# Sorted expert tail of a fused adaLN attention and MoE kernel: full-width zero-padded second down-projection chunk, grouped scatters with staged offsets, early input pool, later weight load

A Trainium2 kernel in Tile, reviewed for correctness before it was run.

## The reference

~~~python
import numpy as np
import jax
import jax.numpy as jnp
def _softmax(x, axis=-1):
    return jax.nn.softmax(x, axis=axis)
def _gelu(x):
    return jax.nn.gelu(x, approximate=True)
def _silu(x):
    return jax.nn.silu(x)
def _sigmoid(x):
    return jax.nn.sigmoid(x)
def _layernorm(x, axis=-1, eps=1e-05):
    m = jnp.mean(x, axis=axis, keepdims=True)
    v = jnp.var(x, axis=axis, keepdims=True)
    return (x - m) / jnp.sqrt(v + eps)
def _scatter_add(tgt, idx, src, axis=0):
    return tgt.at[idx].add(src)
def _segment_sum(src, seg, n):
    return jax.ops.segment_sum(src, seg, n)
kernel_name = 'mk_adaln_d1_jaxref_r8_efa4a6'
def setup_inputs(seed: int=0):
    np.random.seed(seed)
    _w = jnp.asarray
    def _L0_attn_setup():
        import jax, jax.numpy as jnp
        import numpy as np
        HEADS = 16
        DIM_HEAD = 128
        SCALE = 16.0
        EPS = 1e-05
        def _layernorm(x, g):
            mu = jnp.mean(x, axis=-1, keepdims=True)
            var = jnp.mean((x - mu) ** 2, axis=-1, keepdims=True)
            return (x - mu) * jax.lax.rsqrt(var + EPS) * g
        def _l2norm(t):
            return t * jax.lax.rsqrt(jnp.sum(t * t, axis=-1, keepdims=True) + 1e-12)
        key = jax.random.key(seed)
        ks = jax.random.split(key, 5)
        B, N, dim = (2, 256, 256)
        hidden = HEADS * DIM_HEAD
        x = jax.random.normal(ks[0], (B, N, dim), dtype=jnp.float32)
        g_norm = jnp.ones((dim,), dtype=jnp.float32)
        Wq = jax.random.normal(ks[1], (dim, hidden), dtype=jnp.float32) * dim ** (-0.5)
        Wkv = jax.random.normal(ks[2], (dim, 2 * DIM_HEAD), dtype=jnp.float32) * dim ** (-0.5)
        Wout = jax.random.normal(ks[3], (hidden, dim), dtype=jnp.float32) * hidden ** (-0.5)
        g_out = jnp.ones((dim,), dtype=jnp.float32)
        return {'x': x, 'g_norm': g_norm, 'Wq': Wq, 'Wkv': Wkv, 'Wout': Wout, 'g_out': g_out}
    _L0_attn_in = _L0_attn_setup()
    def _L0_ffn_setup():
        import jax, jax.numpy as jnp
        import numpy as np
        H = 256
        I = 176
        E = 8
        K = 2
        B, S = (4, 256)
        def _moe(x, router_w, w1, w2):
            b, s, h = x.shape
            xf = x.reshape(-1, h)
            T = xf.shape[0]
            logits = xf @ router_w.T
            topk_vals, topk_idx = jax.lax.top_k(logits, K)
            topk_w = jax.nn.softmax(topk_vals, axis=-1)
            exp_id = topk_idx.reshape(-1)
            exp_w = topk_w.reshape(-1)
            order = jnp.argsort(exp_id)
            x_sorted = xf[order // K]
            counts = jnp.bincount(exp_id, length=E).astype(jnp.int32)
            y1 = jax.lax.ragged_dot(x_sorted, jnp.swapaxes(w1, 1, 2), counts)
            gate, up = jnp.split(y1, 2, axis=-1)
            y_act = jax.nn.silu(gate) * up
            y2 = jax.lax.ragged_dot(y_act, jnp.swapaxes(w2, 1, 2), counts)
            inv = jnp.argsort(order)
            y_pairs = y2[inv] * exp_w[:, None]
            y = y_pairs.reshape(T, K, h).sum(axis=1)
            return y.reshape(b, s, h)
        key = jax.random.key(seed)
        k1, k2, k3, k4 = jax.random.split(key, 4)
        x = jax.random.normal(k1, (B, S, H), dtype=jnp.float32)
        router_w = jax.random.normal(k2, (E, H), dtype=jnp.float32) * 0.02
        w1 = jax.random.normal(k3, (E, 2 * I, H), dtype=jnp.float32) * 0.02
        w2 = jax.random.normal(k4, (E, H, I), dtype=jnp.float32) * 0.02
        return {'x': x, 'router_w': router_w, 'w1': w1, 'w2': w2}
    _L0_ffn_in = _L0_ffn_setup()
    _L0_c = _w((lambda *s: np.random.randn(*s).astype(np.float32) * 0.05)(2, 256))
    _L0_wmod = _w((lambda *s: np.random.randn(*s).astype(np.float32) * 0.05)(256, 6 * 256) * 256 ** (-0.5))
    _d = {'L0_attn_x': _L0_attn_in['x'], 'L0_attn_g_norm': _L0_attn_in['g_norm'], 'L0_attn_Wq': _L0_attn_in['Wq'], 'L0_attn_Wkv': _L0_attn_in['Wkv'], 'L0_attn_Wout': _L0_attn_in['Wout'], 'L0_attn_g_out': _L0_attn_in['g_out'], 'L0_ffn_router_w': _L0_ffn_in['router_w'], 'L0_ffn_w1': _L0_ffn_in['w1'], 'L0_ffn_w2': _L0_ffn_in['w2'], 'L0_c': _L0_c, 'L0_wmod': _L0_wmod}
    _x0 = _d['L0_attn_x']
    _d['L0_attn_x'] = jax.random.normal(jax.random.fold_in(jax.random.key(seed), 1), (2, 1024, 256), dtype=_x0.dtype)
    del _x0
    return _d
def reference(L0_attn_x, L0_attn_g_norm, L0_attn_Wq, L0_attn_Wkv, L0_attn_Wout, L0_attn_g_out, L0_ffn_router_w, L0_ffn_w1, L0_ffn_w2, L0_c, L0_wmod):
    def _L0_attn_ref(x, g_norm, Wq, Wkv, Wout, g_out):
        import jax, jax.numpy as jnp
        import numpy as np
        HEADS = 16
        DIM_HEAD = 128
        SCALE = 16.0
        EPS = 1e-05
        def _layernorm(x, g):
            mu = jnp.mean(x, axis=-1, keepdims=True)
            var = jnp.mean((x - mu) ** 2, axis=-1, keepdims=True)
            return (x - mu) * jax.lax.rsqrt(var + EPS) * g
        def _l2norm(t):
            return t * jax.lax.rsqrt(jnp.sum(t * t, axis=-1, keepdims=True) + 1e-12)
        B, N, dim = x.shape
        xn = _layernorm(x, g_norm)
        q = xn @ Wq
        kv = xn @ Wkv
        k, v = (kv[..., :DIM_HEAD], kv[..., DIM_HEAD:])
        q = q.reshape(B, N, HEADS, DIM_HEAD).transpose(0, 2, 1, 3)
        q = q * SCALE
        q = _l2norm(q)
        k = _l2norm(k)
        s = jnp.sqrt(SCALE).astype(x.dtype)
        q = q * s
        k = k * s
        sim = jnp.einsum('bhid,bjd->bhij', q, k)
        attn = jax.nn.softmax(sim.astype(jnp.float32), axis=-1).astype(sim.dtype)
        out = jnp.einsum('bhij,bjd->bhid', attn, v)
        out = out.transpose(0, 2, 1, 3).reshape(B, N, HEADS * DIM_HEAD)
        out = out @ Wout
        return _layernorm(out, g_out)
    def _L0_ffn_ref(x, router_w, w1, w2):
        import jax, jax.numpy as jnp
        import numpy as np
        H = 256
        I = 176
        E = 8
        K = 2
        B, S = (4, 256)
        def _moe(x, router_w, w1, w2):
            b, s, h = x.shape
            xf = x.reshape(-1, h)
            T = xf.shape[0]
            logits = xf @ router_w.T
            topk_vals, topk_idx = jax.lax.top_k(logits, K)
            topk_w = jax.nn.softmax(topk_vals, axis=-1)
            exp_id = topk_idx.reshape(-1)
            exp_w = topk_w.reshape(-1)
            order = jnp.argsort(exp_id)
            x_sorted = xf[order // K]
            counts = jnp.bincount(exp_id, length=E).astype(jnp.int32)
            y1 = jax.lax.ragged_dot(x_sorted, jnp.swapaxes(w1, 1, 2), counts)
            gate, up = jnp.split(y1, 2, axis=-1)
            y_act = jax.nn.silu(gate) * up
            y2 = jax.lax.ragged_dot(y_act, jnp.swapaxes(w2, 1, 2), counts)
            inv = jnp.argsort(order)
            y_pairs = y2[inv] * exp_w[:, None]
            y = y_pairs.reshape(T, K, h).sum(axis=1)
            return y.reshape(b, s, h)
        return _moe(x, router_w, w1, w2)
    x = L0_attn_x
    mod = (_silu(L0_c) @ L0_wmod).reshape(L0_c.shape[0], 6, 1, -1)
    sa, ca, ga, sb, cb, gb = (mod[:, 0], mod[:, 1], mod[:, 2], mod[:, 3], mod[:, 4], mod[:, 5])
    ga = (2 * (ga >= 0) - 1) * jnp.maximum(jnp.abs(ga), 0.25)
    gb = (2 * (gb >= 0) - 1) * jnp.maximum(jnp.abs(gb), 0.25)
    h = _layernorm(x, axis=-1) * (1 + ca) + sa
    x = x + ga * _L0_attn_ref(h, L0_attn_g_norm, L0_attn_Wq, L0_attn_Wkv, L0_attn_Wout, L0_attn_g_out)
    h = _layernorm(x, axis=-1) * (1 + cb) + sb
    x = x + gb * _L0_ffn_ref(h, L0_ffn_router_w, L0_ffn_w1, L0_ffn_w2)
    return x
_drawn_inputs = setup_inputs
def setup_inputs(seed=0):
    import zlib
    import numpy as np
    out = dict(_drawn_inputs(seed))
    spreads = {'L0_attn_g_norm': (1.0, 0.2), 'L0_attn_g_out': (1.0, 0.2)}
    factors = {'L0_ffn_router_w': 8.0, 'L0_ffn_w1': 8.0, 'L0_ffn_w2': 8.0}
    for name, (base, spread) in spreads.items():
        noise = np.random.default_rng([zlib.crc32(name.encode()), seed]).standard_normal(out[name].shape)
        drawn = base * np.exp(spread * noise) if base else spread * noise
        out[name] = jnp.asarray(drawn.astype(out[name].dtype))
    for name, factor in factors.items():
        out[name] = (out[name] * factor).astype(out[name].dtype)
    return out
~~~

## The kernel before

This version passed the check below.

~~~python
from contextlib import ExitStack
import concourse.bass as bass
import concourse.tile as tile
from concourse import mybir
from concourse.bass import ts
from concourse.masks import make_identity
from concourse._compat import with_exitstack
FP = mybir.dt.float32
I32 = mybir.dt.int32
AF = mybir.ActivationFunctionType
ALU = mybir.AluOpType
AX = mybir.AxisListType
PSUM = bass.MemoryType.PSUM
P = 128
EPS = 1e-5
L2_EPS = 1e-12
HEADS = 16
SCALE = 16.0
ROOT_SCALE = 4.0
FAR = -3.0e38
@with_exitstack
def tile_adaln_attention_moe(
    ctx: ExitStack,
    tc: tile.TileContext,
    x: bass.AP,
    g_norm: bass.AP,
    wq: bass.AP,
    wkv: bass.AP,
    wout: bass.AP,
    g_out: bass.AP,
    router: bass.AP,
    w1: bass.AP,
    w2: bass.AP,
    cT: bass.AP,
    wmod: bass.AP,
    out: bass.AP,
):
    nc = tc.nc
    B, N, D = x.shape
    DC = D // P
    T = B * N
    NT = T // P
    TPB = N // P
    HID = wq.shape[1]
    DH = HID // HEADS
    QB = 512
    QT = QB // P
    NBLK = T // QB
    NJ = N // P
    PAIR = 2
    E = router.shape[1]
    I2 = w1.shape[2]
    I = I2 // 2
    FC = E * I // P
    IR = I - P
    TOP = 2
    NTS = (NBLK - 1) * QT
    NM = (TOP * NTS * P + E * (P - 1)) // P
    MOST = NTS
    xt = x.rearrange("b (t p) d -> p (b t) d", p=P)
    ot = out.rearrange("b (t p) d -> p (b t) d", p=P)
    const = ctx.enter_context(tc.tile_pool(name="const", bufs=1))
    keep = ctx.enter_context(tc.tile_pool(name="keep", bufs=1))
    xs = keep.tile([P, NT, D], FP, name="xs")
    hT = keep.tile([P, NT, DC, P], FP, name="hT")
    rows = hT.rearrange("p t c q -> p t (c q)")
    chosen = keep.tile([P, NT, TOP, E], FP, name="chosen")
    share = keep.tile([P, NT, TOP], FP, name="share")
    place = keep.tile([P, NTS, TOP], FP, name="place")
    place_i = keep.tile([P, NTS, TOP], I32, name="place_i")
    at_w1 = keep.tile([P, NM], I32, name="at_w1")
    at_w2 = keep.tile([P, NM], I32, name="at_w2")
    wkv_sb = const.tile([P, DC, 2 * DH], FP, name="wkv_sb")
    wq_sb = const.tile([P, DC, HID], FP, tag="wq", name="wq_sb")
    wout_sb = const.tile([P, HEADS, D], FP, name="wout_sb")
    rt_sb = const.tile([P, DC, E], FP, name="rt_sb")
    cT_sb = const.tile([P, DC, B], FP, name="cT_sb")
    gn_col = const.tile([P, DC], FP, name="gn_col")
    wmod_sb = keep.tile([P, DC, 6 * D], FP, tag="w1", name="wmod_sb")
    wmod_in = wmod.rearrange("(c p) n -> p c n", p=P)
    wq_in = wq.rearrange("(c p) n -> p c n", p=P)
    nc.sync.dma_start(out=cT_sb, in_=cT.rearrange("(c p) b -> p c b", p=P))
    for t in range(PAIR):
        nc.sync.dma_start(out=xs[:, t, :], in_=xt[:, t, :])
    nc.sync.dma_start(out=wmod_sb[:, :, : 2 * D], in_=wmod_in[:, :, : 2 * D])
    for t in range(PAIR, QT):
        nc.sync.dma_start(out=xs[:, t, :], in_=xt[:, t, :])
    nc.sync.dma_start(out=gn_col, in_=g_norm.rearrange("(c p) -> p c", p=P))
    nc.sync.dma_start(out=wkv_sb, in_=wkv.rearrange("(c p) n -> p c n", p=P))
    nc.sync.dma_start(out=wq_sb[:, :, :QB], in_=wq_in[:, :, :QB])
    for t in range(QT, TPB):
        nc.sync.dma_start(out=xs[:, t, :], in_=xt[:, t, :])
    nc.sync.dma_start(out=wq_sb[:, :, QB:], in_=wq_in[:, :, QB:])
    nc.sync.dma_start(out=wmod_sb[:, :, 2 * D :], in_=wmod_in[:, :, 2 * D :])
    nc.sync.dma_start(out=xs[:, TPB:, :], in_=xt[:, TPB:, :])
    nc.sync.dma_start(out=wout_sb, in_=wout.rearrange("(h p) n -> p h n", p=P))
    nc.sync.dma_start(out=rt_sb, in_=router.rearrange("(c p) e -> p c e", p=P))
    ident = const.tile([P, P], FP, name="ident")
    make_identity(nc, ident)
    ones = const.tile([P, P], FP, name="ones")
    nc.vector.memset(ones, 1.0)
    before = const.tile([P, P], FP, name="before")
    nc.gpsimd.affine_select(
        before, ones, [[1, P]], ALU.is_gt, 0.0, base=0, channel_multiplier=-1
    )
    counts = const.tile([P, NM], FP, name="counts")
    for m in range(NM):
        nc.vector.memset(counts[:, m : m + 1], float(m))
    minus_half = const.tile([P, QT], FP, name="minus_half")
    nc.vector.memset(minus_half, -0.5)
    rank = const.tile([P, E], FP, name="rank")
    for e in range(E):
        nc.vector.memset(rank[:, e : e + 1], float(E - e))
    one_ca = const.tile([P, B, D], FP, name="one_ca")
    sa = const.tile([P, B, D], FP, name="sa")
    gg = const.tile([P, B, D], FP, name="gg")
    gb = const.tile([P, B, D], FP, name="gb")
    one_cb = const.tile([P, D], FP, name="one_cb")
    sb = const.tile([P, D], FP, name="sb")
    def rsqrt(out, src, scale, add):
        nc.gpsimd.tensor_scalar(out, src, scale, add, ALU.mult, ALU.add)
        nc.gpsimd.tensor_tensor(out, out, minus_half[:, : out.shape[1]], ALU.pow)
    def statistics(pool, rows, n, name):
        mv = pool.tile([P, QT, 2], FP, tag="mv", name=f"mv_{name}")[:, :n, :]
        for i, row in enumerate(rows):
            st = pool.tile([P, 6], FP, tag="st", name=f"st_{name}_{i}")
            nc.vector.bn_stats(st, row)
            nc.vector.bn_aggr(mv[:, i, :], st)
        rs = pool.tile([P, QT], FP, tag="rs", name=f"rs_{name}")[:, :n]
        rsqrt(rs, mv[:, :, 1], 1.0, EPS)
        return mv, rs
    dram = ctx.enter_context(tc.tile_pool(name="dram", bufs=1, space=bass.MemoryType.DRAM))
    sorted_x = dram.tile([NM * P, D], FP, name="sorted_x")
    sorted_y = dram.tile([NM * P, D], FP, name="sorted_y")
    with ExitStack() as attn:
        big = attn.enter_context(tc.tile_pool(name="big", bufs=1))
        work = attn.enter_context(tc.tile_pool(name="work", bufs=2))
        small = attn.enter_context(tc.tile_pool(name="small", bufs=4))
        ps_s = attn.enter_context(tc.tile_pool(name="ps_s", bufs=3, space=PSUM))
        ps_o = attn.enter_context(tc.tile_pool(name="ps_o", bufs=2, space=PSUM))
        ps_m = attn.enter_context(tc.tile_pool(name="ps_m", bufs=3, space=PSUM))
        gout_bc = work.tile([P, QT, D], FP, tag="proj", name="gout_bc", bufs=1)[:, 0, :]
        nc.sync.dma_start(out=gout_bc, in_=g_out.partition_broadcast(P))
        sc = small.tile([P, DC, B], FP, tag="sc", name="sc", bufs=1)
        nc.scalar.activation(sc, cT_sb, AF.Silu)
        scb = work.tile([P, DC, B, P], FP, tag="scb", name="scb", bufs=1)
        nc.vector.tensor_copy(scb, sc.unsqueeze(3).to_broadcast([P, DC, B, P]))
        def mod_row(b, lo, n, name):
            ps = ps_m.tile([P, 2 * D], FP, tag="mm", name=f"{name}_{b}")
            for c in range(DC):
                nc.tensor.matmul(
                    ps[:, :n],
                    scb[:, c, b, :],
                    wmod_sb[:, c, lo : lo + n],
                    start=(c == 0),
                    stop=(c == DC - 1),
                )
            return ps
        def modulate_in(b):
            ps = mod_row(b, 0, 2 * D, "s_c")
            nc.vector.tensor_scalar(one_ca[:, b, :], ps[:, D:], 1.0, None, ALU.add)
            nc.scalar.copy(sa[:, b, :], ps[:, :D])
        def gate(dst, b, lo, name):
            ps = mod_row(b, lo, D, name)
            g = work.tile([P, D], FP, tag="h", name=f"g_{name}{b}")
            nc.vector.tensor_copy(g, ps[:, :D])
            mag = work.tile([P, D], FP, tag="z", name=f"mag_{name}{b}")
            nc.vector.scalar_tensor_tensor(mag, g, -1.0, g, ALU.mult, ALU.max)
            nc.vector.tensor_scalar(mag, mag, 0.25, None, ALU.max)
            nc.vector.tensor_scalar(g, g, 0.0, 2.0, ALU.is_ge, ALU.mult)
            nc.vector.scalar_tensor_tensor(dst, g, -1.0, mag, ALU.add, ALU.mult)
        def gate_a(b):
            gate(gg[:, b, :], b, 2 * D, "ga")
            nc.vector.tensor_tensor(gg[:, b, :], gg[:, b, :], gout_bc, ALU.mult)
        def gate_b(b):
            gate(gb[:, b, :], b, 5 * D, "gb")
        def modulate_moe(b):
            ps = mod_row(b, 3 * D, 2 * D, "s_b")
            nc.vector.tensor_scalar(one_cb, ps[:, D:], 1.0, None, ALU.add)
            nc.scalar.copy(sb, ps[:, :D])
        def clear_sorted():
            zero = work.tile([P, D], FP, tag="h", name="zero")
            nc.vector.memset(zero, 0.0)
            nc.sync.dma_start(
                out=sorted_x.rearrange("(m p) d -> p m d", p=P),
                in_=zero.unsqueeze(1).to_broadcast([P, NM, D]),
            )
        w1_at = []
        def load_w1():
            w1_sb = keep.tile([P, E, DC, I2], FP, tag="w1", name="w1_sb")
            w1_in = w1.rearrange("(c p) e i -> p e c i", p=P)
            for c in range(DC):
                nc.sync.dma_start(out=w1_sb[:, :, c, :], in_=w1_in[:, :, c, :])
            w1_at.append(w1_sb)
        def load_w2():
            w2s = const.tile([P, E, 2, D], FP, tag="wq", name="w2s")
            w2_in = w2.rearrange("(e i) n -> i e n", i=I)
            nc.sync.dma_start(out=w2s[:, :, 0, :], in_=w2_in[:P])
            nc.sync.dma_start(out=w2s[:IR, :, 1, :], in_=w2_in[P:])
            w1_at.append(w2s)
        kT = big.tile([P, T], FP, name="kT")
        vs = big.tile([P, NT, DH], FP, name="vs")
        def normalised(src, n, scale, name):
            sq = work.tile([P, n, DH], FP, tag="sq", name=f"sq_{name}", bufs=1)
            rn = small.tile([P, n], FP, tag="rn", name=f"rn_{name}")
            nc.scalar.activation(sq, src, AF.Square)
            nc.vector.tensor_reduce(rn, sq, AX.X, ALU.add)
            rsqrt(rn, rn, 1.0 / ROOT_SCALE**2, L2_EPS / (scale * ROOT_SCALE) ** 2)
            vn = work.tile([P, n, DH], FP, tag=f"vn{n}", name=f"vn_{name}")
            nc.vector.tensor_tensor(
                vn, src, rn.unsqueeze(2).to_broadcast([P, n, DH]), ALU.mult
            )
            return vn
        z_of, kn_of = {}, {}
        def norm_in(t, h, mv, rs, i):
            b = t // TPB
            nc.vector.scalar_tensor_tensor(
                h, xs[:, t, :], mv[:, i, 0:1], one_ca[:, b, :], ALU.subtract, ALU.mult
            )
            nc.vector.scalar_tensor_tensor(
                h, h, rs[:, i : i + 1], sa[:, b, :], ALU.mult, ALU.add
            )
        def norm_again(t, h, mv, rs, i):
            z = work.tile([P, D], FP, tag="z", name=f"z_{t}")
            nc.vector.tensor_scalar(
                z, h, mv[:, i, 0:1], rs[:, i : i + 1], ALU.subtract, ALU.mult
            )
            z_of[t] = z
        def key_value(t, pool, tag):
            z = z_of.pop(t)
            tp = ps_m.tile([P, DC, P], FP, tag="mm", name=f"tp_{t}")
            for c in range(DC):
                nc.tensor.transpose(tp[:, c, :], z[:, ts(c, P)], ident)
            for c in range(DC):
                nc.scalar.activation(
                    hT[:, t, c, :], tp[:, c, :], AF.Copy, scale=gn_col[:, c : c + 1]
                )
            kv = pool.tile([P, 2, DH], FP, tag=tag, name=f"kv_{t}")
            for c in range(DC):
                nc.tensor.matmul(
                    kv.rearrange("p a d -> p (a d)"),
                    hT[:, t, c, :],
                    wkv_sb[:, c, :],
                    start=(c == 0),
                    stop=(c == DC - 1),
                )
            nc.scalar.copy(vs[:, t, :], kv[:, 1, :])
            return kv
        def normalised_keys(tiles, kvs):
            rn = small.tile([P, QT], FP, tag="rn", name=f"rnk_{tiles[0]}")[:, : len(tiles)]
            for i, kv in enumerate(kvs):
                sq = work.tile([P, HG, DH], FP, tag="sq", name=f"sqk_{tiles[i]}", bufs=1)
                nc.scalar.activation(sq[:, 0, :], kv[:, 0, :], AF.Square, accum_out=rn[:, i : i + 1])
            rsqrt(rn, rn, 1.0 / ROOT_SCALE**2, L2_EPS / ROOT_SCALE**2)
            for i, kv in enumerate(kvs):
                kn = work.tile([P, DH], FP, tag="vn1", name=f"vnk_{tiles[i]}")
                nc.vector.tensor_scalar(kn, kv[:, 0, :], rn[:, i : i + 1], None, ALU.mult)
                kn_of[tiles[i]] = kn
        def prep_norm(t):
            mv, rs = statistics(small, [xs[:, t, :]], 1, f"p{t}")
            h = work.tile([P, D], FP, tag="h", name=f"h_{t}")
            norm_in(t, h, mv, rs, 0)
            mv, rs = statistics(small, [h], 1, f"n{t}")
            norm_again(t, h, mv, rs, 0)
        def prep_kv(t):
            normalised_keys([t], [key_value(t, ps_m, "mm")])
        def prep_key(t):
            kp = ps_m.tile([P, P], FP, tag="mm", name=f"kp_{t}")
            nc.tensor.transpose(kp, kn_of.pop(t), ident)
            nc.scalar.copy(kT[:, ts(t, P)], kp)
        HG = QB // DH
        NG = HEADS // HG
        CW = P // HG
        class Queries:
            def __init__(self, blk):
                self.blk = blk
                self.groups = []
                self.units = [(g, i) for g in range(NG) for i in range(QT)]
                self.made = []
            def make(self, pool=ps_m, tag="mm"):
                g, i = self.units.pop(0)
                q = pool.tile([P, HG, DH], FP, tag=tag, name=f"q_{self.blk}_{i}_{g}")
                for c in range(DC):
                    nc.tensor.matmul(
                        q.rearrange("p h d -> p (h d)"),
                        hT[:, self.blk * QT + i, c, :],
                        wq_sb[:, c, ts(g, QB)],
                        start=(c == 0),
                        stop=(c == DC - 1),
                    )
                self.made.append((g, i, normalised(q, HG, SCALE, f"q{self.blk}_{i}_{g}")))
            def turn(self, only_act=False):
                g, i, qn = self.made.pop(0)
                tp = ps_m.tile([P, HG, P], FP, tag="mm", name=f"qp_{self.blk}_{i}_{g}")
                for j in range(HG):
                    nc.tensor.transpose(tp[:, j, :], qn[:, j, :], ident)
                if i == 0:
                    self.groups.append(
                        big.tile([P, HG, QB], FP, tag="qT", name=f"qT_{self.blk}_{g}", bufs=NG + 1)
                    )
                dst = self.groups[g][:, :, ts(i, P)]
                if i % 2 and not only_act:
                    nc.vector.tensor_copy(dst, tp)
                else:
                    nc.scalar.copy(dst, tp)
            def head(self, h):
                return self.groups[h // HG][:, h % HG, :]
        def attention(blk, q, steps, besides):
            b = blk * QB // N
            sums, outs, probs = {}, {}, {}
            left = {h: NJ for h in range(HEADS)}
            def score(h, j):
                s = ps_s.tile([P, QB], FP, tag="s", name=f"s_{blk}_{h}_{j}")
                nc.tensor.matmul(
                    s, kT[:, ts(b * NJ + j, P)], q.head(h), start=True, stop=True
                )
                p = work.tile([P, QB], FP, tag="p", name=f"p_{blk}_{h}_{j}", bufs=4)
                nc.scalar.activation(p, s, AF.Exp)
                probs[h, j] = p
            def gather(h, j):
                p = probs.pop((h, j))
                if j == 0:
                    outs[h] = ps_o.tile([P, QB], FP, tag="o", name=f"o_{blk}_{h}")
                    sums[h] = work.tile(
                        [P, QB], FP, tag="sum", name=f"sum_{blk}_{h}", bufs=HG + 1
                    )
                    probs[h] = p
                nc.tensor.matmul(
                    outs[h], vs[:, b * NJ + j, :], p, start=(j == 0), stop=(j == NJ - 1)
                )
                if j:
                    first = probs.pop(h) if j == 1 else sums[h]
                    nc.vector.tensor_tensor(sums[h], first, p, ALU.add)
                if j == NJ - 1:
                    nc.scalar.copy(q.head(h), outs.pop(h))
            def close(h0):
                den = ps_m.tile([P, QB], FP, tag="mm", name=f"den_{blk}_{h0}")
                for i in range(HG):
                    nc.tensor.matmul(
                        den[i * CW : (i + 1) * CW, :],
                        ones[:, :CW],
                        sums.pop(h0 + i),
                        start=True,
                        stop=True,
                    )
                rden = work.tile([P, QB], FP, tag="rden", name=f"rden_{blk}_{h0}", bufs=1)
                nc.vector.reciprocal(rden, den)
                for i in range(HG):
                    wide = work.tile([P, QB], FP, tag="wide", name=f"wide_{blk}_{h0 + i}")
                    nc.gpsimd.partition_broadcast(wide, rden[i * CW : i * CW + 1, :])
                    nc.vector.tensor_tensor(
                        q.head(h0 + i), q.head(h0 + i), wide, ALU.mult
                    )
            AHEAD = 2
            for s in steps[:AHEAD]:
                score(*s)
            for n, (h, j) in enumerate(steps):
                for f in besides.pop(n, ()):
                    f()
                if n + AHEAD < len(steps):
                    score(*steps[n + AHEAD])
                gather(h, j)
                if j == 2 and h and h % HG == 0:
                    close(h - HG)
            assert not besides
            return lambda: close(HEADS - HG)
        def project(blk, q, last):
            o = work.tile([P, QT, D], FP, tag="proj", name=f"proj_{blk}", bufs=1)
            def heads(ps, i, lo, hi):
                for h in range(lo, hi):
                    nc.tensor.matmul(
                        ps,
                        q.head(h)[:, ts(i, P)],
                        wout_sb[:, h, :],
                        start=(h == 0),
                        stop=(h == HEADS - 1),
                    )
            first = HEADS - HG
            ps = [ps_m.tile([P, D], FP, tag="mm", name=f"pr_{blk}_{i}") for i in range(2)]
            heads(ps[0], 0, 0, 3)
            last()
            heads(ps[0], 0, 3, first)
            heads(ps[1], 1, 0, first)
            for i in range(2):
                heads(ps[i], i, first, HEADS)
                nc.scalar.copy(o[:, i, :], ps[i])
            for i in range(2, QT):
                ps = ps_m.tile([P, D], FP, tag="mm", name=f"pr_{blk}_{i}")
                heads(ps, i, 0, HEADS)
                nc.scalar.copy(o[:, i, :], ps)
            return o
        class Settle:
            def __init__(self, blk, o):
                self.blk, self.o = blk, o
                self.ls = keep.tile([P, QT, E], FP, tag="ls", name=f"ls_{blk}")
                self.pools(work, small, ps_m, "mm")
            def pools(self, wide, small, psum, tag):
                self.wide, self.small, self.psum, self.tag = wide, small, psum, tag
            def residual(self):
                blk, o = self.blk, self.o
                b = blk * QB // N
                t0 = blk * QT
                mv, rs = statistics(small, [o[:, i, :] for i in range(QT)], QT, f"o{blk}")
                for i in range(QT):
                    nc.vector.tensor_scalar(
                        o[:, i, :], o[:, i, :], mv[:, i, 0:1], rs[:, i : i + 1],
                        ALU.subtract, ALU.mult,
                    )
                    nc.vector.tensor_tensor(o[:, i, :], o[:, i, :], gg[:, b, :], ALU.mult)
                at = xs[:, t0 : t0 + QT, :]
                nc.vector.tensor_tensor(at, at, o, ALU.add)
            def norms(self):
                blk = self.blk
                self.mv, self.rs = statistics(
                    self.small, [xs[:, blk * QT + i, :] for i in range(QT)], QT, f"x{blk}"
                )
            def logits(self, i):
                t = self.blk * QT + i
                dense = t >= NTS
                row = rows[:, t, :]
                if dense:
                    row = self.wide.tile([P, D], FP, tag="z", name=f"row_{t}")
                nc.vector.scalar_tensor_tensor(
                    row, xs[:, t, :], self.mv[:, i, 0:1], one_cb, ALU.subtract, ALU.mult
                )
                nc.vector.scalar_tensor_tensor(
                    row, row, self.rs[:, i : i + 1], sb, ALU.mult, ALU.add
                )
                tp = self.psum.tile([P, DC, P], FP, tag=self.tag, name=f"tp2_{t}")
                for c in range(DC):
                    nc.tensor.transpose(tp[:, c, :], row[:, ts(c, P)], ident)
                if dense:
                    rT = hT[:, t]
                else:
                    rT = self.wide.tile([P, DC, P], FP, tag="h", name=f"rT_{t}")
                nc.scalar.copy(rT, tp)
                lg = self.psum.tile([P, E], FP, tag=self.tag, name=f"lg_{t}")
                for c in range(DC):
                    nc.tensor.matmul(
                        lg, rT[:, c, :], rt_sb[:, c, :], start=(c == 0), stop=(c == DC - 1)
                    )
                nc.vector.tensor_copy(self.ls[:, i, :], lg)
            def weights(self):
                blk, ls = self.blk, self.ls
                t0 = blk * QT
                def wide(a):
                    return a.unsqueeze(2).to_broadcast([P, QT, E])
                def largest(k):
                    m = self.small.tile([P, QT], FP, tag="m", name=f"m_{blk}_{k}")
                    at = chosen[:, t0 : t0 + QT, k, :]
                    nc.vector.tensor_reduce(m, ls, AX.X, ALU.max)
                    nc.vector.tensor_tensor(at, ls, wide(m), ALU.is_equal)
                    nc.vector.tensor_tensor(
                        at, at, rank.unsqueeze(1).to_broadcast([P, QT, E]), ALU.mult
                    )
                    r = self.small.tile([P, QT], FP, tag="r", name=f"r_{blk}_{k}")
                    nc.vector.tensor_reduce(r, at, AX.X, ALU.max)
                    nc.vector.tensor_tensor(at, at, wide(r), ALU.is_equal)
                    return m, at
                m1, at1 = largest(0)
                nc.vector.scalar_tensor_tensor(ls, at1, FAR, ls, ALU.mult, ALU.add)
                m2, at2 = largest(1)
                p1, e2 = share[:, t0 : t0 + QT, 0], share[:, t0 : t0 + QT, 1]
                nc.vector.tensor_tensor(e2, m2, m1, ALU.subtract)
                nc.scalar.activation(e2, e2, AF.Exp)
                nc.vector.tensor_scalar(p1, e2, 1.0, None, ALU.add)
                nc.vector.reciprocal(p1, p1)
                nc.vector.tensor_tensor(e2, e2, p1, ALU.mult)
                if t0 >= NTS:
                    wts = ls
                    at3 = self.small.tile([P, QT, E], FP, tag="at", name=f"at_{blk}")
                    nc.vector.tensor_tensor(at3, at1, wide(p1), ALU.mult)
                    nc.vector.tensor_tensor(wts, at2, wide(e2), ALU.mult)
                    nc.vector.tensor_tensor(wts, wts, at3, ALU.add)
                    return wts
        filled = keep.tile([P, E], FP, name="filled")
        nc.vector.memset(filled, 0.0)
        end = keep.tile([P, E], FP, name="end")
        def count(blk):
            t0 = blk * QT
            n = QT * TOP
            pairs = chosen[:, t0 : t0 + QT].rearrange("p t k e -> p (t k) e")
            ps = ps_m.tile([P, 2, n, E], FP, tag="mm", name=f"count_{blk}")
            for i, m in enumerate((before, ones)):
                nc.tensor.matmul(
                    ps[:, i].rearrange("p n e -> p (n e)"),
                    m,
                    pairs.rearrange("p n e -> p (n e)"),
                    start=True,
                    stop=True,
                )
            own = work.tile([P, n, E], FP, tag="z", name=f"own_{blk}")
            for i in range(n):
                nc.vector.tensor_tensor(own[:, i], ps[:, 0, i], filled, ALU.add)
                nc.vector.tensor_tensor(filled, filled, ps[:, 1, i], ALU.add)
            nc.vector.tensor_tensor(own, own, pairs, ALU.mult)
            nc.vector.tensor_reduce(
                place[:, t0 : t0 + QT].rearrange("p t k -> p (t k)"), own, AX.X, ALU.add
            )
        def bases():
            over = work.tile([P, E, MOST], FP, tag="z", name="over")
            nc.vector.tensor_scalar(
                over, counts[:, :MOST].unsqueeze(1).to_broadcast([P, E, MOST]), float(P), None, ALU.mult
            )
            nc.vector.tensor_tensor(
                over, filled.unsqueeze(2).to_broadcast([P, E, MOST]), over, ALU.is_gt
            )
            nc.vector.tensor_reduce(filled, over, AX.X, ALU.add)
            nc.vector.tensor_copy(end[:, 0:1], filled[:, 0:1])
            for e in range(1, E):
                nc.vector.tensor_tensor(
                    end[:, e : e + 1], end[:, e - 1 : e], filled[:, e : e + 1], ALU.add
                )
            nc.vector.tensor_tensor(filled, end, filled, ALU.subtract)
            nc.vector.tensor_scalar(filled, filled, float(P), None, ALU.mult)
            n = NTS * TOP
            base = work.tile([P, n, E], FP, tag="h", name="base")
            nc.vector.tensor_tensor(
                base,
                chosen[:, :NTS].rearrange("p t k e -> p (t k) e"),
                filled.unsqueeze(1).to_broadcast([P, n, E]),
                ALU.mult,
            )
            first = work.tile([P, n], FP, tag="z", name="first")
            nc.vector.tensor_reduce(first, base, AX.X, ALU.add)
            nc.vector.tensor_tensor(
                place_i.rearrange("p t k -> p (t k)"),
                place.rearrange("p t k -> p (t k)"),
                first,
                ALU.add,
            )
            past = work.tile([P, NM, E], FP, tag="h", name="past")
            nc.vector.tensor_tensor(
                past,
                counts.unsqueeze(2).to_broadcast([P, NM, E]),
                end.unsqueeze(1).to_broadcast([P, NM, E]),
                ALU.is_ge,
            )
            owner = work.tile([P, NM], FP, tag="z", name="owner")
            nc.vector.tensor_reduce(owner, past, AX.X, ALU.add)
            nc.vector.tensor_scalar(owner, owner, float(E - 1), None, ALU.min)
            nc.vector.tensor_scalar(at_w1, owner, float(DC * I2), None, ALU.mult)
            nc.vector.tensor_scalar(at_w2, owner, float(2 * D), None, ALU.mult)
        def scatter(t, k):
            nc.gpsimd.indirect_dma_start(
                out=sorted_x,
                out_offset=bass.IndirectOffsetOnAxis(ap=place_i[:, t, k : k + 1], axis=0),
                in_=rows[:, t, :],
                in_offset=None,
            )
        def warm(n, name):
            ps = ps_m.tile([P, QB], FP, tag="mm", name=f"warm_{name}")
            for _ in range(n):
                nc.tensor.matmul(
                    ps.rearrange("p (a b) -> p a b", b=P),
                    ones,
                    ones.unsqueeze(1).to_broadcast([P, QB // P, P]),
                    start=True,
                    stop=True,
                )
        q = Queries(0)
        pairs = [list(range(t, t + PAIR)) for t in range(0, QT, PAIR)]
        first = [statistics(small, [xs[:, t, :] for t in ts2], PAIR, f"p{ts2[0]}") for ts2 in pairs]
        warm(3, "a")
        modulate_in(0)
        warm(5, "b")
        second, hs = [], {}
        for ts2, (mv, rs) in zip(pairs, first):
            both = work.tile([P, QB], FP, tag="p", name=f"h_{ts2[0]}", bufs=4)
            for i, t in enumerate(ts2):
                hs[t] = both[:, ts(i, D)]
                norm_in(t, hs[t], mv, rs, i)
            second.append(statistics(small, [hs[t] for t in ts2], PAIR, f"n{ts2[0]}"))
        for n, (ts2, (mv, rs)) in enumerate(zip(pairs, second)):
            for i, t in enumerate(ts2):
                norm_again(t, hs[t], mv, rs, i)
            normalised_keys(ts2, [key_value(t, ps_o, "o") for t in ts2])
            for t in ts2:
                q.make(ps_s, "s")
            if n:
                for t in ts2:
                    q.turn(True)
            for t in ts2:
                prep_key(t)
        for t in ts2:
            q.turn(True)
        HALF = NJ // 2
        settle = None
        for blk in range(NBLK):
            steps = [(h, j) for h in range(HEADS) for j in range(NJ)]
            if blk == 0:
                steps[: 2 * NJ] = [
                    (h, j + k) for k in (0, HALF) for h in range(2) for j in range(HALF)
                ]
            besides = {n: [] for n in range(len(steps))}
            def at(h, j, f, *a):
                besides[h * NJ + j].append(lambda: f(*a))
            after = Queries(blk + 1) if blk + 1 < NBLK else None
            for h in range(HEADS):
                src = q if h < HEADS - HG else after
                if src is not None:
                    at(h, 0, src.make)
                    at(h, 4, src.turn)
            if settle is not None:
                for i in range(QT):
                    at(1 + i, 2, settle.logits, i)
                at(1 + QT, 2, settle.weights)
                at(1 + QT, 4, count, blk - 1)
            if blk == 0:
                for i, t in enumerate(range(QT, TPB)):
                    at(0, i, prep_norm, t)
                    at(0, i + 1, prep_kv, t)
                    at(0, i + 2, prep_key, t)
                for b in range(B):
                    at(2 + b, 3, gate_a, b)
                    at(2 + b, 6, gate_b, b)
                at(5, 3, modulate_moe, 0)
                at(5, 6, modulate_in, 1)
                at(15, 7, clear_sorted)
            if blk == N // QB:
                at(QT + 3, 2, modulate_moe, 1)
                at(QT + 4, 2, load_w1)
            if blk == NBLK - 1:
                at(QT + 2, 2, bases)
                for n in range(TOP * NTS):
                    at(QT + 3 + n // 3, 1 + n % 3 * 2, scatter, n // TOP, n % TOP)
                at(HEADS - HG, 2, load_w2)
            for t in range(TPB, NT):
                h = 8 + t - TPB
                if blk == 0:
                    at(h, 1, prep_norm, t)
                    at(h, 3, prep_kv, t)
                    at(h, 6, prep_key, t)
            last = attention(blk, q, steps, besides)
            settle = Settle(blk, project(blk, q, last))
            settle.residual()
            if after is not None:
                settle.norms()
            q = after
        w1_sb, w2s = w1_at
    with ExitStack() as moe:
        mw = moe.enter_context(tc.tile_pool(name="mw", bufs=2))
        mx = moe.enter_context(tc.tile_pool(name="mx", bufs=4))
        mg = moe.enter_context(tc.tile_pool(name="mg", bufs=3))
        ms = moe.enter_context(tc.tile_pool(name="ms", bufs=2))
        ps_u = moe.enter_context(tc.tile_pool(name="ps_u", bufs=3, space=PSUM))
        ps_t = moe.enter_context(tc.tile_pool(name="ps_t", bufs=3, space=PSUM))
        ps_y = moe.enter_context(tc.tile_pool(name="ps_y", bufs=2, space=PSUM))
        w2_sb = mw.tile([P, FC, D], FP, name="w2_sb", bufs=1)
        nc.sync.dma_start(out=w2_sb, in_=w2.rearrange("(f p) n -> p f n", p=P))
        w1_flat = w1_sb.rearrange("p e c i -> p (e c i)")
        w2_flat = w2s.rearrange("p e c d -> p (e c d)")
        last = (E - 1) * DC * I2
        class Sorted:
            def __init__(self, m):
                self.m = m
                self.x = mx.tile([P, D], FP, tag="x", name=f"x_{m}")
                nc.sync.dma_start(out=self.x, in_=sorted_x[ts(m, P), :])
            def turn(self):
                m = self.m
                tp = ps_t.tile([P, DC, P], FP, tag="t", name=f"xp_{m}")
                for c in range(DC):
                    nc.tensor.transpose(tp[:, c, :], self.x[:, ts(c, P)], ident)
                self.xT = mg.tile([P, DC, P], FP, tag="xT", name=f"xT_{m}")
                if m % 2:
                    nc.vector.tensor_copy(self.xT, tp)
                else:
                    nc.scalar.copy(self.xT, tp)
            def up(self):
                m = self.m
                at = nc.values_load(
                    at_w1[0:1, m : m + 1],
                    engines=[mybir.EngineType.PE],
                    min_val=0,
                    max_val=last,
                    skip_runtime_bounds_check_because="the expert's number is clamped",
                )
                u = ps_u.tile([P, I2], FP, tag="u", name=f"su_{m}")
                for c in range(DC):
                    nc.tensor.matmul(
                        u,
                        self.xT[:, c, :],
                        w1_flat[:, c * I2 :][:, bass.ds(at, I2)],
                        start=(c == 0),
                        stop=(c == DC - 1),
                    )
                g = mg.tile([P, I], FP, tag="g", name=f"sg_{m}")
                nc.scalar.activation(g, u[:, :I], AF.Silu)
                self.act = mg.tile([P, I], FP, tag="sact", name=f"sact_{m}")
                nc.vector.tensor_tensor(self.act, g, u[:, I:], ALU.mult)
            def turn_back(self):
                m = self.m
                tp = ps_t.tile([P, 2, P], FP, tag="t", name=f"ap_{m}")
                nc.tensor.transpose(tp[:, 0, :], self.act[:, :P], ident)
                nc.tensor.transpose(tp[:IR, 1, :], self.act[:, P:], ident)
                self.actT = mg.tile([P, 2, P], FP, tag="sactT", name=f"sactT_{m}")
                nc.scalar.copy(self.actT[:, 0, :], tp[:, 0, :])
                nc.vector.tensor_copy(self.actT[:IR, 1, :], tp[:IR, 1, :])
            def down(self):
                m = self.m
                at = nc.values_load(
                    at_w2[0:1, m : m + 1],
                    engines=[mybir.EngineType.PE],
                    min_val=0,
                    max_val=(E - 1) * 2 * D,
                    skip_runtime_bounds_check_because="the expert's number is clamped",
                )
                y = ps_y.tile([P, D], FP, tag="y", name=f"sy_{m}")
                for c, k in enumerate((P, IR)):
                    nc.tensor.matmul(
                        y,
                        self.actT[:k, c, :],
                        w2_flat[:k, c * D :][:, bass.ds(at, D)],
                        start=(c == 0),
                        stop=(c == 1),
                    )
                ysb = mg.tile([P, D], FP, tag="ysb", name=f"ysb_{m}")
                if m % 2:
                    nc.scalar.copy(ysb, y)
                else:
                    nc.vector.tensor_copy(ysb, y)
                nc.sync.dma_start(out=sorted_y[ts(m, P), :], in_=ysb)
        def hidden(t):
            act = mw.tile([P, E, I], FP, tag="act", name=f"act_{t}")
            for e in range(E):
                u = ps_u.tile([P, I2], FP, tag="u", name=f"u_{t}_{e}")
                for c in range(DC):
                    nc.tensor.matmul(
                        u,
                        hT[:, t, c, :],
                        w1_sb[:, e, c, :],
                        start=(c == 0),
                        stop=(c == DC - 1),
                    )
                g = mg.tile([P, I], FP, tag="g", name=f"g_{t}_{e}")
                nc.scalar.activation(g, u[:, :I], AF.Silu)
                nc.vector.scalar_tensor_tensor(
                    act[:, e, :], g, wts[:, t - NTS, e : e + 1], u[:, I:], ALU.mult, ALU.mult
                )
            return act
        def down(t, act):
            flat = act.rearrange("p e i -> p (e i)")
            actT = mw.tile([P, FC, P], FP, tag="actT", name=f"actT_{t}")
            for n, f0 in enumerate(range(0, FC, 4)):
                k = min(4, FC - f0)
                tp = ps_t.tile([P, 4, P], FP, tag="t", name=f"at_{t}_{f0}")
                for f in range(k):
                    nc.tensor.transpose(tp[:, f, :], flat[:, ts(f0 + f, P)], ident)
                if n % 2:
                    nc.vector.tensor_copy(actT[:, f0 : f0 + k, :], tp[:, :k, :])
                else:
                    nc.scalar.copy(actT[:, f0 : f0 + k, :], tp[:, :k, :])
            y = ps_y.tile([P, D], FP, tag="y", name=f"y_{t}")
            for f in range(FC):
                nc.tensor.matmul(
                    y, actT[:, f, :], w2_sb[:, f, :], start=(f == 0), stop=(f == FC - 1)
                )
            finish(t, y)
        def finish(t, y):
            res = mw.tile([P, D], FP, tag="res", name=f"res_{t}")
            nc.vector.tensor_tensor(res, y, gb[:, t // TPB, :], ALU.mult)
            nc.vector.tensor_tensor(res, res, xs[:, t, :], ALU.add)
            nc.sync.dma_start(out=ot[:, t, :], in_=res)
        def combine(t):
            ys = []
            for k in range(TOP):
                y = mx.tile([P, D], FP, tag=f"y{k}", name=f"y{k}_{t}")
                nc.gpsimd.indirect_dma_start(
                    out=y,
                    out_offset=None,
                    in_=sorted_y,
                    in_offset=bass.IndirectOffsetOnAxis(ap=place_i[:, t, k : k + 1], axis=0),
                )
                ys.append(y)
            nc.vector.tensor_scalar(ys[0], ys[0], share[:, t, 0:1], None, ALU.mult)
            nc.vector.scalar_tensor_tensor(
                ys[0], ys[1], share[:, t, 1:2], ys[0], ALU.mult, ALU.add
            )
            finish(t, ys[0])
        settle.pools(mg, ms, ps_t, "t")
        tiles = {}
        for m in range(NM + 4):
            if m < NM:
                tiles[m] = Sorted(m)
                tiles[m].turn()
            if 0 <= m - 1 < NM:
                tiles[m - 1].up()
            if 0 <= m - 3 < NM:
                tiles[m - 3].turn_back()
            if 0 <= m - 4 < NM:
                tiles.pop(m - 4).down()
            if m == 1:
                settle.norms()
            if 4 <= m < 4 + QT:
                settle.logits(m - 4)
            if m == 4 + QT:
                wts = settle.weights()
        before_ = None
        done = 0
        for t in range(NTS, NT):
            act = hidden(t)
            if before_ is not None:
                down(*before_)
            before_ = (t, act)
            for _ in range(NTS // QT):
                combine(done)
                done += 1
        down(*before_)
_OUT = ((2, 1024, 256), "float32")
def kernel(**inputs):
    import numpy as np
    import concourse.bacc as bacc
    from concourse.bass_utils import run_bass_kernel_spmd
    w2 = np.asarray(inputs["L0_ffn_w2"])
    laid = [
        ("x", inputs["L0_attn_x"]),
        ("g_norm", inputs["L0_attn_g_norm"]),
        ("wq", inputs["L0_attn_Wq"]),
        ("wkv", inputs["L0_attn_Wkv"]),
        ("wout", inputs["L0_attn_Wout"]),
        ("g_out", inputs["L0_attn_g_out"]),
        ("router", np.asarray(inputs["L0_ffn_router_w"]).T),
        ("w1", np.asarray(inputs["L0_ffn_w1"]).transpose(2, 0, 1)),
        ("w2", w2.transpose(0, 2, 1).reshape(-1, w2.shape[1])),
        ("cT", np.asarray(inputs["L0_c"]).T),
        ("wmod", inputs["L0_wmod"]),
    ]
    nc = bacc.Bacc("TRN2", target_bir_lowering=False, num_devices=1)
    arrays, args = {}, []
    for name, a in laid:
        a = np.ascontiguousarray(a)
        arrays[f"in_{name}_dram"] = a
        args.append(
            nc.dram_tensor(
                f"in_{name}_dram", a.shape, mybir.dt.from_np(a.dtype), kind="ExternalInput"
            ).ap()
        )
    shape, dtype = _OUT
    args.append(
        nc.dram_tensor(
            "out_dram", shape, mybir.dt.from_np(np.dtype(dtype)), kind="ExternalOutput"
        ).ap()
    )
    with tile.TileContext(nc) as tc:
        tile_adaln_attention_moe(tc, *args)
    r = run_bass_kernel_spmd(nc, [arrays], core_ids=[0])
    return r.results[0]["out_dram"]
~~~

## The change

The change trims the sorted mixture-of-experts phase and its hand-over from attention. The 176-wide activation is padded with zeros to 256 in three persistent tiles, and the expert weights get matching zero rows. Each tile then needs two plain 128-wide transposes, one evacuation and two full-contraction matmuls. Scatters go out in groups of three from a small staged copy of the offsets. The pool for sorted inputs opens before attention so its loads need not wait for attention's buffers, the dense weights load at the ninth trip, and one combine multiply moves to ScalarE.

~~~diff
--- before.py
+++ after.py
@@ -131,8 +131,9 @@
         return mv, rs
     dram = ctx.enter_context(tc.tile_pool(name="dram", bufs=1, space=bass.MemoryType.DRAM))
     sorted_x = dram.tile([NM * P, D], FP, name="sorted_x")
     sorted_y = dram.tile([NM * P, D], FP, name="sorted_y")
+    mx = ctx.enter_context(tc.tile_pool(name="mx", bufs=4))
     with ExitStack() as attn:
         big = attn.enter_context(tc.tile_pool(name="big", bufs=1))
         work = attn.enter_context(tc.tile_pool(name="work", bufs=2))
         small = attn.enter_context(tc.tile_pool(name="small", bufs=4))
@@ -194,8 +195,9 @@
             w1_at.append(w1_sb)
         def load_w2():
             w2s = const.tile([P, E, 2, D], FP, tag="wq", name="w2s")
             w2_in = w2.rearrange("(e i) n -> i e n", i=I)
+            nc.gpsimd.memset(w2s[:, :, 1, :], 0.0)
             nc.sync.dma_start(out=w2s[:, :, 0, :], in_=w2_in[:P])
             nc.sync.dma_start(out=w2s[:IR, :, 1, :], in_=w2_in[P:])
             w1_at.append(w2s)
         kT = big.tile([P, T], FP, name="kT")
@@ -540,15 +542,18 @@
             nc.vector.tensor_reduce(owner, past, AX.X, ALU.add)
             nc.vector.tensor_scalar(owner, owner, float(E - 1), None, ALU.min)
             nc.vector.tensor_scalar(at_w1, owner, float(DC * I2), None, ALU.mult)
             nc.vector.tensor_scalar(at_w2, owner, float(2 * D), None, ALU.mult)
-        def scatter(t, k):
-            nc.gpsimd.indirect_dma_start(
-                out=sorted_x,
-                out_offset=bass.IndirectOffsetOnAxis(ap=place_i[:, t, k : k + 1], axis=0),
-                in_=rows[:, t, :],
-                in_offset=None,
-            )
+        def scatter(n0, n):
+            to = work.tile([P, HG, DH], I32, tag="sq", name=f"to_{n0}", bufs=1)[:, 0, :n]
+            nc.vector.tensor_copy(to, place_i.rearrange("p t k -> p (t k)")[:, n0 : n0 + n])
+            for i in range(n):
+                nc.gpsimd.indirect_dma_start(
+                    out=sorted_x,
+                    out_offset=bass.IndirectOffsetOnAxis(ap=to[:, i : i + 1], axis=0),
+                    in_=rows[:, (n0 + i) // TOP, :],
+                    in_offset=None,
+                )
         def warm(n, name):
             ps = ps_m.tile([P, QB], FP, tag="mm", name=f"warm_{name}")
             for _ in range(n):
                 nc.tensor.matmul(
@@ -621,10 +626,10 @@
                 at(QT + 3, 2, modulate_moe, 1)
                 at(QT + 4, 2, load_w1)
             if blk == NBLK - 1:
                 at(QT + 2, 2, bases)
-                for n in range(TOP * NTS):
-                    at(QT + 3 + n // 3, 1 + n % 3 * 2, scatter, n // TOP, n % TOP)
+                for n in range(TOP * NTS // 3):
+                    at(QT + 3 + n, 3, scatter, 3 * n, 3)
                 at(HEADS - HG, 2, load_w2)
             for t in range(TPB, NT):
                 h = 8 + t - TPB
                 if blk == 0:
@@ -639,16 +644,19 @@
             q = after
         w1_sb, w2s = w1_at
     with ExitStack() as moe:
         mw = moe.enter_context(tc.tile_pool(name="mw", bufs=2))
-        mx = moe.enter_context(tc.tile_pool(name="mx", bufs=4))
+        my = moe.enter_context(tc.tile_pool(name="my", bufs=4))
         mg = moe.enter_context(tc.tile_pool(name="mg", bufs=3))
         ms = moe.enter_context(tc.tile_pool(name="ms", bufs=2))
         ps_u = moe.enter_context(tc.tile_pool(name="ps_u", bufs=3, space=PSUM))
         ps_t = moe.enter_context(tc.tile_pool(name="ps_t", bufs=3, space=PSUM))
         ps_y = moe.enter_context(tc.tile_pool(name="ps_y", bufs=2, space=PSUM))
         w2_sb = mw.tile([P, FC, D], FP, name="w2_sb", bufs=1)
-        nc.sync.dma_start(out=w2_sb, in_=w2.rearrange("(f p) n -> p f n", p=P))
+        TURNS = 3
+        acts = [mw.tile([P, 2 * P], FP, name=f"sact_{i}", bufs=1) for i in range(TURNS)]
+        for a in acts:
+            nc.gpsimd.memset(a[:, I:], 0.0)
         w1_flat = w1_sb.rearrange("p e c i -> p (e c i)")
         w2_flat = w2s.rearrange("p e c d -> p (e c d)")
         last = (E - 1) * DC * I2
         class Sorted:
@@ -685,18 +693,20 @@
                         stop=(c == DC - 1),
                     )
                 g = mg.tile([P, I], FP, tag="g", name=f"sg_{m}")
                 nc.scalar.activation(g, u[:, :I], AF.Silu)
-                self.act = mg.tile([P, I], FP, tag="sact", name=f"sact_{m}")
-                nc.vector.tensor_tensor(self.act, g, u[:, I:], ALU.mult)
+                self.act = acts[m % TURNS]
+                nc.vector.tensor_tensor(self.act[:, :I], g, u[:, I:], ALU.mult)
             def turn_back(self):
                 m = self.m
                 tp = ps_t.tile([P, 2, P], FP, tag="t", name=f"ap_{m}")
-                nc.tensor.transpose(tp[:, 0, :], self.act[:, :P], ident)
-                nc.tensor.transpose(tp[:IR, 1, :], self.act[:, P:], ident)
+                for c in range(2):
+                    nc.tensor.transpose(tp[:, c, :], self.act[:, ts(c, P)], ident)
                 self.actT = mg.tile([P, 2, P], FP, tag="sactT", name=f"sactT_{m}")
-                nc.scalar.copy(self.actT[:, 0, :], tp[:, 0, :])
-                nc.vector.tensor_copy(self.actT[:IR, 1, :], tp[:IR, 1, :])
+                if m % 2:
+                    nc.scalar.copy(self.actT, tp)
+                else:
+                    nc.vector.tensor_copy(self.actT, tp)
             def down(self):
                 m = self.m
                 at = nc.values_load(
                     at_w2[0:1, m : m + 1],
@@ -705,13 +715,13 @@
                     max_val=(E - 1) * 2 * D,
                     skip_runtime_bounds_check_because="the expert's number is clamped",
                 )
                 y = ps_y.tile([P, D], FP, tag="y", name=f"sy_{m}")
-                for c, k in enumerate((P, IR)):
+                for c in range(2):
                     nc.tensor.matmul(
                         y,
-                        self.actT[:k, c, :],
-                        w2_flat[:k, c * D :][:, bass.ds(at, D)],
+                        self.actT[:, c, :],
+                        w2_flat[:, c * D :][:, bass.ds(at, D)],
                         start=(c == 0),
                         stop=(c == 1),
                     )
                 ysb = mg.tile([P, D], FP, tag="ysb", name=f"ysb_{m}")
@@ -763,17 +773,17 @@
             nc.sync.dma_start(out=ot[:, t, :], in_=res)
         def combine(t):
             ys = []
             for k in range(TOP):
-                y = mx.tile([P, D], FP, tag=f"y{k}", name=f"y{k}_{t}")
+                y = my.tile([P, D], FP, tag=f"y{k}", name=f"y{k}_{t}")
                 nc.gpsimd.indirect_dma_start(
                     out=y,
                     out_offset=None,
                     in_=sorted_y,
                     in_offset=bass.IndirectOffsetOnAxis(ap=place_i[:, t, k : k + 1], axis=0),
                 )
                 ys.append(y)
-            nc.vector.tensor_scalar(ys[0], ys[0], share[:, t, 0:1], None, ALU.mult)
+            nc.scalar.activation(ys[0], ys[0], AF.Copy, scale=share[:, t, 0:1])
             nc.vector.scalar_tensor_tensor(
                 ys[0], ys[1], share[:, t, 1:2], ys[0], ALU.mult, ALU.add
             )
             finish(t, ys[0])
@@ -790,8 +800,10 @@
             if 0 <= m - 4 < NM:
                 tiles.pop(m - 4).down()
             if m == 1:
                 settle.norms()
+            if m == 8:
+                nc.sync.dma_start(out=w2_sb, in_=w2.rearrange("(f p) n -> p f n", p=P))
             if 4 <= m < 4 + QT:
                 settle.logits(m - 4)
             if m == 4 + QT:
                 wts = settle.weights()
~~~

## The check

The check is the build for the chip, then a run in the instruction-level simulator with its race detector on. The run must end, and the outputs must be finite and agree with the reference within bounds. The ways it can end:

A. it passes
B. a data race: two accesses to the same memory (SBUF, PSUM or DRAM) that nothing orders, a PSUM bank conflict among them
C. a semaphore race: a wait that different increments can meet, or an increment or clear that is not ordered with a wait and can change what the wait sees
D. deadlock or hang: instructions wait on each other for ever, whether the build finds the cycle, the simulator stops, or the run times out
E. NaN or inf turns up in an output or on the way
F. wrong values: finite, but they differ from the reference by more than the check allows
G. a read of memory that was never written or still holds another tile's data, or an access out of bounds
H. the build refuses the kernel: no space, an operand or instruction that the hardware rules do not allow, or a check of the builder such as low-precision accumulation
I. the chip stops the program with an error

## The review, before the run

Sizes used: NT=16, NTS=12, NM=31, E=8, I=176, IR=48, D=256, TURNS=3.

**SBUF space.** `mx` now stays live beside the attention pools and adds 4 × 1 KiB per partition.
- `const` is about 46.9 KB and `keep` about 57.1 KB, with the `w1` tag sized by `w1_sb` at 22,528 B.
- `big` is 57.3 KB, including five 8 KiB `qT` slots. `work` is about 42.0 KB and `small` about 0.8 KB.
- With `mx` the total is about 208,200 B. The Trainium skill's SBUF page gives about 208 KiB usable, which is 212,992 B.
- It fits with under 5 KB spare. The MoE phase is far smaller. PSUM pools are unchanged at 8 banks in each phase.

**`acts` reuse.** `up(m)` writes `acts[m % TURNS]` at trip m+1, and `turn_back(m)` reads it at trip m+3.
- The next writer, `up(m+3)`, comes at trip m+4, after that read in program order. Tile orders it as a WAR on a persistent tile.
- `memset(a[:, I:], 0.0)` fills columns 176..255 and `self.act[:, :I]` fills 0..175, so both transposes read only written bytes. No later write touches the pad.
- The three tiles have distinct names and no tag. If the names did not give separate slots, `bufs=1` would deadlock at build. Every untagged tile in `const` and `keep` already relies on its name, though always one equal to its variable.

**Padded contraction.** `tp[:, 1, :]` holds 48 real rows and 80 zero rows, and the full `actT` is copied.
- `memset(w2s[:, :, 1, :], 0.0)` precedes the DMA into `w2s[:IR, :, 1, :]`. They overlap in one tile, so they are ordered.
- Rows 48..127 are therefore 0 × 0, with no NaN from unwritten memory.
- The largest dynamic end is 256 + 3584 + 256 = 4096, exactly the row length.

**`w2s` slot.** It takes the `wq` slot, and both tiles are 16 KiB.
- The first writer is now a Pool memset, while the SP DMA writes a disjoint half. The earlier `actT` also had two engines writing disjoint parts of a rotating tile.
- Query units are made four in the previous block and twelve at heads 0..11. The last `wq` read is at head 11, before `load_w2` at head 12.

**Scatter staging.** `to` borrows the `sq` tag with `bufs=1`. It is int32, 2 KiB, the same size as its neighbours.
- DVE writes `to`, three indirect DMAs read the offsets, and the next `sq` writer is ScalarE in `normalised` at the next head.
- Release of `to` waits for all its accessors, provided the offset operand counts as one. The passing version already needed that operand tracked for `place_i`.
- Flat index n0+i equals t·TOP+k, and the source row `(n0 + i) // TOP` matches it.
- Eight groups of three cover 24 offsets at heads 7..14. All follow `bases` at head 6, and every key exists in `besides`.
- The int32 copy is exact, since places stay below 31·128.
- All waits point backwards in program order: Pool waits on DVE and earlier scatters, then ScalarE waits on Pool. No cycle arises.

**Input loads.** `sorted_x[ts(m, P), :]` may now start earlier, but it remains a tracked read after the scatters and the clear. `mx` opens before the attention stack and closes after it, so pool nesting holds.

**`w2_sb` load.** It is issued at m == 8, before any dense `down`, and Tile makes the matmuls wait.

**Combine.** `AF.Copy` with a per-partition scale is already used with `gn_col`. `share[:, t, 0:1]` is written for all t < 12. The result is the same fp32 product.

**PSUM.** The two transposes fill disjoint columns of one bank and nothing accumulates there. One engine evacuates the tile per trip.

Least trusted: the `to` tile in the single `sq` slot, whose safety rests on offset reads being counted before the slot is handed on. The default tag of `acts` comes next. Neither shows a concrete fault.

Chances: A 0.86, B 0.03, C 0.01, D 0.04, E 0.01, F 0.02, G 0.01, H 0.02, I 0.00.

Forecast: A.

## The result

The version passed the check. It also gave the right result on a Trainium2 chip.

## Which parts matter

Each of these was run through the same check:

- the change without its part at lines 544 to 626 (from `def scatter(t, k):`) of the kernel before: passed the check

## Why

The full change passed, and it also gave the right result on a Trainium2 chip. The change without its scatter part passed too, so both forms of the scatter pass the check beside the other edits. The reasons below are read from the code; the slips named are not run.

**Padded activations.** `tiles[m - 1].up()` puts the write of tile j at trip j+1, and `tiles[m - 3].turn_back()` puts its read at trip j+3. The next writer of `acts[m % TURNS]` with `TURNS = 3` is tile j+3, at trip j+4.
- Three is the smallest count that works. With two, `up` of tile j+2 runs in trip j+3, and `up` stands before `turn_back` in the loop body.
- Tile would order that write before the read, so tile j would be computed from another tile's activations: finite, wrong values and no race.

**Zeros on both sides of the contraction.** The second transpose reads columns 128 to 255, of which 176 to 255 are pad. `nc.gpsimd.memset(a[:, I:], 0.0)` writes them once, and `self.act[:, :I]` never touches them.
- On the weight side, `nc.gpsimd.memset(w2s[:, :, 1, :], 0.0)` stands before `nc.sync.dma_start(out=w2s[:IR, :, 1, :], in_=w2_in[P:])`. The two overlap in rows 0 to 47, so Tile keeps that order.
- Dropping either memset would leave unwritten or stale bytes in its operand. Placing the weight memset after the loads would erase 48 real rows.

**Staged offsets.** `to` shares the single `sq` slot with the squares in `normalised`. DVE writes it after `bases`, three indirect DMAs read it, and the slot passes on only when those readers are done.
- Eight groups of three cover the 24 pairs at heads 7 to 14, and `(n0 + i) // TOP` names the right source row. A divisor one too large would send rows from the wrong tiles, and one group too few would leave three pairs out.
- Since the version with direct `place_i` offsets also passes, the staging is not needed to pass this check.

**Early pool.** `mx` adds 4 KiB per partition while attention's pools are live, about 208,200 bytes in all. The SBUF page of the Trainium skill gives about 208 KiB usable, so under 5 KB is spare. A further attention tile of 8 KiB, such as one more `qT` slot, would not fit by this count. The early loads still read `sorted_x`, a tracked tile that the clear and the scatters write first in program order.

**Slots and late load.** `w2s` takes the `wq` slot at head 12, one head after the last query unit is made. `w2_sb` is loaded when `m == 8`, a trip reached once, before any dense `down`.

**Combine.** `AF.Copy` with a per-partition scale computes the same product as the DVE multiply it replaces; the runs show agreement within the check's bounds, not bit for bit.

The runs do not separate the padding, the early pool, the late load and the combine from one another. They also do not show what any part gains in time.

## On a chip

A simulator pass alone does not show how the DMAs and engines interleave in time on a chip. Here the stated result answers the question of values for what was run, since the version was also right on a Trainium2 chip. Speed there, and behaviour over many runs, rest on nothing shown.

## The review in hindsight

The forecast was right. The deciding steps were counting trips for `acts` ("comes at trip m+4, after that read in program order") and checking that both halves of the padded contraction are written ("Rows 48..127 are therefore 0 × 0"). Adding up the SBUF bytes closed the other real risk.

The doubt about the untagged `acts` tiles was settled by the build: three tiles made in a list, told apart only by name, did not deadlock over a slot. The doubt about `to` was settled as well, since the full version passed with offsets read from the shared slot.

One statement is too broad. "the next `sq` writer is ScalarE in `normalised` at the next head" holds for the groups at heads 7 to 10. Query units stop at head 11, so the groups at heads 11 to 13 are followed in the slot by another `to`, written by DVE. The ordering argument is the same, so the conclusion stands.

## What to carry to other kernels

When a partial contraction is padded to full width, check that the pad of both operands is written, that the zero fill comes before the load it overlaps, and that no later write touches the pad. When a rotating pool tag becomes a hand-indexed list of tiles, count the trips from write to read and look at the order inside the loop body: under Tile, too few tiles can give wrong values rather than a race. When a pool is opened earlier, add up the bytes per partition against the usable size on the skill's SBUF page.
